# A change to a kernel

A Trainium2 kernel in Tile for eight cores. Each change is traced through the code before it is run; then its result is given, and at the end why.

## The inputs

From the reference program:

~~~python
kernel_name = 'mk_macaron_d1_jaxref_r4_d84acc'
~~~

The reference program's inputs, by name, type and shape, before any split over the cores:

~~~text
L0_attn_u: bfloat16 [2, 2048, 512]
L0_attn_W_in: bfloat16 [1160, 512]
L0_attn_conv_w: bfloat16 [640, 1, 4]
L0_attn_conv_b: bfloat16 [640]
L0_attn_W_out: bfloat16 [512, 512]
L0_attn_A_log: bfloat16 [8]
L0_attn_D_param: bfloat16 [8]
L0_attn_dt_bias: bfloat16 [8]
L0_ffn_W_up: bfloat16 [2048, 512]
L0_ffn_W_gate: bfloat16 [2048, 512]
L0_ffn_W_down: bfloat16 [512, 2048]
~~~

## The kernel

This version passes the check below.

~~~python
from contextlib import ExitStack
import ml_dtypes
import numpy as np
import concourse.bass as bass
from concourse import mybir
from concourse.libnrt import PhysicalAddress, get_dma_mask_from_physical, logical_to_physical_core_id
F32 = mybir.dt.float32
BF = mybir.dt.bfloat16
HF = mybir.dt.float16
ALU = mybir.AluOpType
ACTF = mybir.ActivationFunctionType
AX = mybir.AxisListType
GROUP = [list(range(8))]
LN_EPS = 1e-5
Q_EPS = 1e-8
def input_shard_spec():
    eight = ("core_a", "core_b", "hbm")
    return {
        "L0_attn_u": (None, eight, None),
        "L0_ffn_W_up": (eight, None),
        "L0_ffn_W_gate": (eight, None),
        "L0_attn_W_in": (eight, None),
        "L0_attn_W_out": (eight, None),
    }
def _tables():
    bf = ml_dtypes.bfloat16
    k, m = np.meshgrid(np.arange(128), np.arange(128), indexing="ij")
    triu = (k <= m).astype(np.float32)
    tril = (k > m).astype(np.float32)
    ones = np.ones((128, 128), np.float32)
    dupb = (k == m % 64).astype(np.float32)
    dupc = (k == 64 + m % 64).astype(np.float32)
    c16 = np.concatenate([tril, triu, ones], axis=1).astype(np.float16)
    cbf = np.concatenate([triu, dupb, dupc], axis=1).astype(bf)
    trep = np.repeat(triu[:, :, None], 16, axis=2).reshape(128, 2048).astype(np.float16)
    hot = np.zeros((16, 2, 4, 128), np.float32)
    for blk in range(2):
        for q in range(4):
            for h in range(2):
                hot[blk * 8 + 2 * q + h, blk, q, h * 64:h * 64 + 64] = 1.0
    hot = hot.reshape(16, 1024).astype(bf)
    per_core = np.zeros((8, 80), np.float32)
    for r in range(8):
        if r > 0:
            per_core[r, r - 1] = 1.0
        for s in range(8):
            per_core[r, 72 + s] = 0.0 if s < r else -1e30
            for u in range(8):
                per_core[r, 8 + s * 8 + u] = 1.0 if s < u < r else 0.0
    return c16, cbf, trep, hot, per_core
def kernel(tc, ins, outs):
    nc = tc.nc
    out = outs[0]
    c16_np, cbf_np, trep_np, hot_np, core_np = _tables()
    c16_d = nc.inline_tensor(c16_np, name="c16_table")
    cbf_d = nc.inline_tensor(cbf_np, name="cbf_table")
    trep_d = nc.inline_tensor(trep_np, name="trep_table")
    hot_d = nc.inline_tensor(hot_np, name="hot_table")
    core_d = nc.inline_tensor(core_np, name="core_table")
    def after(late, early):
        tc.add_manual_dep(late.ins, early.ins.name,
                          mybir.DependencyInfo(mybir.DependencyClass.Sync, mybir.DependencyReason.DATA), reason="order")
    def bc(ap, shape):
        return ap.to_broadcast(shape)
    es = ExitStack()
    with es:
        sb = es.enter_context(tc.sbuf_pool(name="persist", bufs=1))
        wk = es.enter_context(tc.sbuf_pool(name="work", bufs=3))
        w1 = es.enter_context(tc.sbuf_pool(name="work1", bufs=1))
        wk3 = es.enter_context(tc.sbuf_pool(name="work3", bufs=3))
        es.enter_context(tc.manual_schedule(engines={mybir.EngineType.PE, mybir.EngineType.Activation, mybir.EngineType.DVE, mybir.EngineType.Pool}))
        pu = es.enter_context(tc.psum_pool(name="pu", bufs=3))
        pm = es.enter_context(tc.psum_pool(name="pm", bufs=3))
        py = es.enter_context(tc.psum_pool(name="py", bufs=2))
        wu = sb.tile([128, 2, 512], BF, name="wu")
        wg = sb.tile([128, 2, 512], BF, name="wg")
        wd = sb.tile([128, 4, 8, 32], BF, name="wd")
        x0 = [sb.tile([128, 2, 512], BF, name=f"x0_{b}") for b in range(2)]
        idb_t = sb.tile([128, 128], BF, name="idb")
        idb = idb_t[:]
        u_in = ins["L0_attn_u"]
        nc.sync.dma_start(out=wu[:], in_=ins["L0_ffn_W_up"][:, :].rearrange("(t p) d -> p t d", p=128))
        nc.gpsimd.memset(idb, 0.0)
        nc.gpsimd.affine_select(out=idb, in_=idb, compare_op=ALU.not_equal, fill=1.0, base=0, pattern=[[-1, 128]], channel_multiplier=1)
        nc.sync.dma_start(out=wg[:], in_=ins["L0_ffn_W_gate"][:, :].rearrange("(t p) d -> p t d", p=128))
        nc.sync.dma_start(out=x0[0][:], in_=u_in[0].rearrange("(t p) d -> p t d", p=128))
        nc.sync.dma_start(out=x0[1][:], in_=u_in[1].rearrange("(t p) d -> p t d", p=128))
        w_in = ins["L0_attn_W_in"]
        wi = w1.tile([128, 2, 512], BF, name="wi", tag="AR")
        wo = w1.tile([64, 512], BF, name="wo", tag="Ed")
        nc.sync.dma_start(out=wi[:, 0, :], in_=w_in[0:128, :])
        nc.sync.dma_start(out=wi[0:18, 1, :], in_=w_in[127:145, :])
        nc.sync.dma_start(out=wo[:], in_=ins["L0_attn_W_out"][:, :])
        pid = nc.sync.partition_id()
        neg_half = sb.tile([128, 1], F32, name="neg_half")
        nc.gpsimd.memset(neg_half[:], -0.5)
        mean32 = sb.tile([128, 128], F32, name="mean32")
        nc.gpsimd.memset(mean32[:], 2.0 ** -20)
        onesr = sb.tile([1, 256], BF, name="onesr")
        nc.gpsimd.memset(onesr[:], 1.0)
        SBS = [[sb.tile([128, 4, 128], BF, name=f"SBS{b}{c}") for c in range(2)] for b in range(2)]
        for t in SBS[0] + SBS[1]:
            nc.gpsimd.memset(t[:], 0.0)
        part = sb.tile([128, 8], F32, name="part")
        part2 = sb.tile([128, 8], F32, name="part2")
        nc.vector.memset(part[:], 0.0)
        nc.vector.memset(part2[:], 0.0)
        warm = sb.tile([128, 1], F32, name="warm")
        nc.scalar.activation(out=warm[:], in_=neg_half[:], func=ACTF.Silu)
        mm = nc.tensor.matmul
        def ln_stats(src, ti):
            st = wk3.tile([128, 6], F32, name="ln_st")
            mv = wk3.tile([128, 2], F32, name="ln_mv")
            rs = wk3.tile([128, 1], F32, name="ln_rs")
            nc.vector.bn_stats(st[:], src[:, ti, :])
            nc.vector.bn_aggr(mv[:], st[:])
            nc.vector.tensor_scalar(out=rs[:], in0=mv[:, 1:2], scalar1=LN_EPS, scalar2=None, op0=ALU.add)
            nc.gpsimd.tensor_tensor(out=rs[:], in0=rs[:], in1=neg_half[:], op=ALU.pow)
            return mv, rs
        def ln_norm(src, ti, stats):
            mv, rs = stats
            xn = wk3.tile([128, 512], BF, name="ln_xn")
            nc.vector.tensor_scalar(out=xn[:], in0=src[:, ti, :], scalar1=mv[:, 0:1], scalar2=rs[:],
                                    op0=ALU.subtract, op1=ALU.mult)
            return xn
        def ln_T(xn, ti, xnT):
            ps = pm.tile([128, 4, 128], BF, name="ps_m")
            for k in range(4):
                nc.tensor.transpose(ps[:, k, :], xn[:, k * 128:(k + 1) * 128], idb)
            nc.scalar.copy(out=xnT[:, :, ti * 128:(ti + 1) * 128], in_=ps[:])
        def ln_both(src):
            stats = [ln_stats(src, ti) for ti in range(2)]
            return [ln_norm(src, ti, stats[ti]) for ti in range(2)]
        W = [sb.tile([128, 8, 32, 8], BF, name=f"W{j}") for j in range(8)]
        DT = [sb.tile([128, 8, 512], BF, name=f"DT{a}") for a in range(2)]
        scl = sb.tile([128, 4], F32, name="scl")
        cout = sb.tile([128, 1], F32, name="cout")
        class Ffn:
            def __init__(self, xT, res, dst, hook=None, mid=None):
                self.xT, self.res, self.dst, self.hook, self.mid = xT, res, dst, hook, mid
                self.h = wk.tile([128, 16, 256], BF, name="h")
                self.todo = [(self.up, i) for i in range(16)] + [(self.down, i) for i in range(8)]
                self.pending = None
            def up(self, i):
                j, a = i // 2, i % 2
                ps = pu.tile([128, 2, 256], F32, name="ps_u")
                for g in range(2):
                    for k in range(4):
                        mm(ps[:, g, :], lhsT=W[j][:].rearrange("p r i m -> p (r i) m")[:, 128 * a:128 * a + 128, 4 * g + k],
                           rhs=self.xT[:, k, :], start=(k == 0), stop=(k == 3))
                def epi():
                    sl = wk3.tile([128, 256], BF, name="sl")
                    nc.scalar.activation(out=sl[:], in_=ps[:, 0, :], func=ACTF.Silu, scale=scl[:, 0:1])
                    nc.vector.tensor_tensor(out=self.h[:, i, :], in0=sl[:], in1=ps[:, 1, :], op=ALU.mult)
                return epi
            def down(self, i):
                ti, part4 = i // 4, i % 4
                if part4 == 0:
                    self.ps = pu.tile([128, 512], F32, name="ps_u")
                ps = self.ps
                for n in range(4 * part4, 4 * part4 + 4):
                    a, j = n // 8, n % 8
                    mm(ps[:], lhsT=self.h[:, 2 * j + a, ti * 128:(ti + 1) * 128], rhs=DT[a][:, j, :], start=(n == 0), stop=(n == 15))
                if part4 < 3:
                    return None
                def epi():
                    if ti == 1 and self.mid:
                        self.mid()
                    nc.vector.scalar_tensor_tensor(out=self.dst[:, ti, :], in0=ps[:], scalar=cout[:], in1=self.res[:, ti, :],
                                                   op0=ALU.mult, op1=ALU.add)
                    if self.hook:
                        self.hook(ti)
                return epi
            def flush(self):
                if self.pending:
                    self.pending()
                    self.pending = None
            def fill(self, n):
                for _ in range(n):
                    if not self.todo:
                        break
                    f, i = self.todo.pop(0)
                    if (f == self.down and i == 0):
                        self.flush()
                    new = f(i)
                    self.flush()
                    self.pending = new
        wiS = sb.tile([128, 145, 4], BF, name="wiS")
        woS = sb.tile([128, 4, 64], BF, name="woS")
        WI = sb.tile([128, 8, 145, 4], BF, name="WI")
        WO = sb.tile([128, 8, 4, 64], BF, name="WO")
        WIv = WI[:].rearrange("p r i k -> p (r i) k")
        cwb = sb.tile([128, 5, 4], BF, name="cwb")
        cbr = sb.tile([1, 896], BF, name="cbr")
        hv = sb.tile([128, 3, 8], BF, name="hv")
        core = sb.tile([128, 80], F32, name="core")
        c16 = sb.tile([128, 384], HF, name="c16")
        cbf = sb.tile([128, 384], BF, name="cbf")
        trep = sb.tile([128, 128, 16], HF, name="trep")
        hot = sb.tile([16, 2, 4, 128], BF, name="hot")
        conv_b = ins["L0_attn_conv_b"]
        def row(ap):
            return ap.rearrange("(o f) -> o f", o=1)
        early = [
            (cwb[:], ins["L0_attn_conv_w"][:, :, :].rearrange("(f p) o j -> p f (o j)", p=128)),
            (hv[:, 0, :], ins["L0_attn_A_log"][:].partition_broadcast(128)),
            (hv[:, 1, :], ins["L0_attn_dt_bias"][:].partition_broadcast(128)),
            (hv[:, 2, :], ins["L0_attn_D_param"][:].partition_broadcast(128)),
            (cbf[:], cbf_d[:, :]),
        ]
        recp = sb.tile([128, 8, 8], F32, name="recp")
        recp2 = sb.tile([128, 8, 8], F32, name="recp2")
        thr = sb.tile([128, 4], F32, name="thr")
        nthr = sb.tile([128, 4], F32, name="nthr")
        sd = sb.tile([128, 3], F32, name="sd")
        junk = w1.tile([128, 1024], BF, name="junk", tag="Mm")
        for w, col, cut in ((wu, 0, 384), (wg, 2, 464)):
            flat = w[:].rearrange("p t d -> p (t d)")
            nc.vector.tensor_reduce(out=part[:, col:col + 1], in_=flat[:, 0:cut], axis=AX.X, op=ALU.add, apply_absolute_value=True)
            nc.scalar.activation(out=junk[:, cut:1024], in_=flat[:, cut:1024], func=ACTF.Abs, accum_out=part[:, col + 1:col + 2])
        xnT = [sb.tile([128, 4, 256], BF, name=f"xnT{b}") for b in range(2)]
        qt = [sb.tile([128, 32, 8], BF, name=f"q{j}") for j in range(8)]
        qd = [sb.tile([128, 512], BF, name=f"qd{a}") for a in range(2)]
        x1 = [sb.tile([128, 2, 512], F32, name=f"x1_{b}") for b in range(2)]
        x2 = x1
        x3 = [sb.tile([128, 2, 512], BF, name=f"x3_{b}") for b in range(2)]
        x1stats = {}
        def hook1(b):
            def f(ti):
                x1stats[b, ti] = ln_stats(x1[b], ti)
            def mid():
                ln_T(ln_norm(x1[b], 0, x1stats[b, 0]), 0, xmTs[b])
            return f, mid
        F10 = Ffn(xnT[0], x0[0], x1[0], *hook1(0))
        def warm_up(n):
            ps = pu.tile([128, 512], F32, name="ps_u")
            for _ in range(n):
                mm(ps[:], lhsT=idb, rhs=wu[:, 0, :], start=True, stop=True)
        shared = [recp[:], recp2[:], WI[:], WO[:]] + [t[:] for t in W] + [t[:] for t in DT]
        pw = [py.tile([128, 8, 4, 32], BF, name="ps_y") for _ in range(2)]
        for w, p in ((wu, pw[0]), (wg, pw[1])):
            for t in range(2):
                for k in range(4):
                    nc.tensor.transpose(p[:, 4 * t:4 * t + 4, k, :], w[:, t, k * 128:(k + 1) * 128], idb)
        with tc.collective(replica_groups=GROUP, shared_outs=shared, sems=14) as cc:
            sems = list(cc.sems)
            def gather(dst, src, sem, pattern):
                n = cc.remote_dma_broadcast_einops(dst, src, remote_sem=sems[sem], repeat=pattern)
                cc.wait_inc(sems[sem], n, acquire=[dst])
            gather(recp[:], part[:], 0, "R p f -> S p R f")
            stats0 = [ln_stats(x0[0], 0)]
            pwS = [w1.tile([128, 8, 4, 32], BF, name="pwS", tag=("rec", "snd_")[g]) for g in range(2)]
            for t in range(2):
                for g in range(2):
                    nc.scalar.copy(out=pwS[g][:, 4 * t:4 * t + 4], in_=pw[g][:, 4 * t:4 * t + 4])
            warm_up(2)
            ps0 = pm.tile([128, 64], F32, name="ps_m")
            mm(ps0[:], lhsT=mean32[:], rhs=recp[:].rearrange("p r k -> p (r k)"), start=True, stop=True)
            ps = pm.tile([128, 4, 146], BF, name="ps_m")
            for k in range(4):
                nc.tensor.transpose(ps[:, k, 0:128], wi[:, 0, k * 128:(k + 1) * 128], idb)
                nc.tensor.transpose(ps[:, k, 128:146], wi[0:18, 1, k * 128:(k + 1) * 128], idb[0:18, 0:18])
            nc.scalar.copy(out=wiS[:, 0:128, :], in_=ps[:, :, 0:128].rearrange("p k i -> p i k"))
            nc.scalar.copy(out=wiS[:, 128:145, :], in_=ps[:, :, 129:146].rearrange("p k i -> p i k"))
            ps = pm.tile([128, 4, 64], BF, name="ps_m")
            for k in range(4):
                nc.tensor.transpose(ps[:, k, :], wo[:, k * 128:(k + 1) * 128], idb[0:64, 0:64])
            nc.scalar.copy(out=woS[:], in_=ps[:])
            warm_up(3)
            nc.vector.tensor_reduce(out=scl[:], in_=ps0[:].rearrange("p (r g k) -> p g r k", r=8, k=2), axis=AX.XY, op=ALU.add)
            nc.vector.tensor_scalar(out=nthr[:], in0=scl[:], scalar1=Q_EPS, scalar2=-0.5, op0=ALU.add, op1=ALU.mult)
            nc.vector.tensor_scalar(out=thr[:], in0=scl[:], scalar1=Q_EPS, scalar2=0.5, op0=ALU.add, op1=ALU.mult)
            below = {}
            def below_of(j0, j1):
                for g in range(2):
                    a = w1.tile([128, j1 - j0, 4, 32], BF, name="qa", tag=("Ch", "xw")[g])
                    nc.vector.tensor_scalar(out=a[:], in0=pwS[g][:, j0:j1], scalar1=nthr[:, g:g + 1], scalar2=None, op0=ALU.is_lt)
                    for j in range(j0, j1):
                        below[g, j] = a[:, j - j0]
            def piece(j):
                for g in range(2):
                    last = nc.vector.scalar_tensor_tensor(out=qt[j][:, :, 4 * g:4 * g + 4].rearrange("p i k -> p k i"), in0=pwS[g][:, j],
                                                          scalar=thr[:, g:g + 1], in1=below[g, j], op0=ALU.is_gt, op1=ALU.subtract)
                gather(W[j][:], qt[j][:], 1 + j, "R p i m -> S p R i m")
                return last
            below_of(0, 1)
            piece(0)
            xn = [ln_norm(x0[0], 0, stats0[0])]
            stats0.append(ln_stats(x0[0], 1))
            ln_T(xn[0], 0, xnT[0])
            xn.append(ln_norm(x0[0], 1, stats0[1]))
            warm_up(2)
            ln_T(xn[1], 1, xnT[0])
            warm_up(1)
            below_of(1, 2)
            q1_done = piece(1)
            wd_v = ins["L0_ffn_W_down"][:, :].rearrange("(k p) (c j i) -> j k p c i", p=128, j=8, i=32)[bass.ds(pid, 1)]
            for k in range(4):
                after(nc.sync.dma_start(out=wd[:, k], in_=wd_v[:, k].rearrange("o p c i -> (o p) c i")), q1_done)
            nc.vector.tensor_scalar(out=scl[:], in0=scl[:], scalar1=Q_EPS, scalar2=None, op0=ALU.add)
            below_of(2, 4)
            piece(2)
            F10.fill(1)
            piece(3)
            below_of(4, 8)
            F10.fill(1)
            piece(4)
            F10.fill(1)
            wd_flat = wd[:].rearrange("p k c i -> p (k c i)")
            piece(5)
            F10.fill(1)
            nc.scalar.activation(out=junk[:, 0:512], in_=wd_flat[:, 0:512], func=ACTF.Abs, accum_out=part2[:, 0:1])
            F10.fill(1)
            nc.scalar.activation(out=junk[:, 512:1024], in_=wd_flat[:, 512:1024], func=ACTF.Abs, accum_out=part2[:, 1:2])
            gather(recp2[:], part2[:], 9, "R p f -> S p R f")
            piece(6)
            F10.fill(1)
            q7_done = piece(7)
            for dst, src in early:
                after(nc.sync.dma_start(out=dst, in_=src), q7_done)
            F10.fill(2)
            ps0 = pm.tile([128, 64], F32, name="ps_m")
            mm(ps0[:], lhsT=mean32[:], rhs=recp2[:].rearrange("p r k -> p (r k)"), start=True, stop=True)
            pwd = py.tile([128, 2, 512], BF, name="ps_y")
            for a in range(2):
                for k in range(4):
                    nc.tensor.transpose(pwd[:, a, k * 128:(k + 1) * 128], wd[:, k, 4 * a:4 * a + 4, :].rearrange("p c i -> p (c i)"), idb)
            nc.vector.tensor_reduce(out=sd[:, 0:1], in_=ps0[:], axis=AX.X, op=ALU.add)
            nc.vector.tensor_scalar(out=sd[:, 1:2], in0=sd[:, 0:1], scalar1=Q_EPS, scalar2=-0.5, op0=ALU.add, op1=ALU.mult)
            nc.vector.tensor_scalar(out=sd[:, 2:3], in0=sd[:, 0:1], scalar1=Q_EPS, scalar2=0.5, op0=ALU.add, op1=ALU.mult)
            nc.vector.tensor_tensor(out=cout[:], in0=scl[:, 1:2], in1=sd[:, 2:3], op=ALU.mult)
            F10.fill(1)
            t = []
            for a in range(2):
                t.append(w1.tile([128, 512], BF, name="qa4", tag=("Ch", "xw")[a]))
                nc.vector.tensor_scalar(out=t[a][:], in0=pwd[:, a, :], scalar1=sd[:, 1:2], scalar2=None, op0=ALU.is_lt)
            for a in range(2):
                last_q = nc.vector.scalar_tensor_tensor(out=qd[a][:], in0=pwd[:, a, :], scalar=sd[:, 2:3], in1=t[a][:],
                                                        op0=ALU.is_gt, op1=ALU.subtract)
                gather(DT[a][:], qd[a][:], 10 + a, "R p d -> S p R d")
                F10.fill(1)
            gather(WI[:], wiS[:], 12, "R p i k -> S p R i k")
            gather(WO[:], woS[:], 13, "R p f d -> S p R f d")
        F10.fill(2)
        stats0 = [ln_stats(x0[1], 0)]
        F10.fill(1)
        stats0.append(ln_stats(x0[1], 1))
        F10.fill(1)
        xn = [ln_norm(x0[1], ti, stats0[ti]) for ti in range(2)]
        F10.fill(2)
        late = [
            (cbr[:, 0:640], row(conv_b[:])),
            (cbr[:, 640:704], row(conv_b[512:576])),
            (cbr[:, 704:768], row(conv_b[512:576])),
            (cbr[:, 768:832], row(conv_b[576:640])),
            (cbr[:, 832:896], row(conv_b[576:640])),
            (core[:], core_d[bass.ds(pid, 1), :].rearrange("o k -> (o k)").partition_broadcast(128)),
            (c16[:], c16_d[:, :]),
            (trep[:], trep_d[:, :].rearrange("p (t c) -> p t c", c=16)),
            (hot[:], hot_d[:, :].rearrange("p (b q m) -> p b q m", b=2, q=4)),
        ]
        for dst, src in late:
            after(nc.sync.dma_start(out=dst, in_=src), last_q)
        triub, dupb, dupc = (cbf[:, i * 128:(i + 1) * 128] for i in range(3))
        tril16, triu16, ones16 = (c16[:, i * 128:(i + 1) * 128] for i in range(3))
        A2 = sb.tile([128, 2, 8], F32, name="A2")
        dtb = sb.tile([128, 2, 8], F32, name="dtb")
        dg = sb.tile([128, 20, 128], BF, name="dg")
        dgB = sb.tile([128, 4, 128], BF, name="dgB")
        dgC = sb.tile([128, 4, 128], BF, name="dgC")
        DI = sb.tile([128, 8, 128], BF, name="DI")
        cwf = cwb[:].rearrange("p f j -> p (f j)")
        for i in range(0, 20, 4):
            nc.gpsimd.tensor_tensor(out=dg[:, i:i + 4, :], in0=bc(idb.unsqueeze(1), [128, 4, 128]),
                                    in1=bc(cwf[:, i:i + 4].unsqueeze(2), [128, 4, 128]), op=ALU.mult)
        nc.gpsimd.tensor_tensor(out=dgB[:], in0=bc(dupb.unsqueeze(1), [128, 4, 128]),
                                in1=bc(cwf[:, 16:20].unsqueeze(2), [128, 4, 128]), op=ALU.mult)
        nc.gpsimd.tensor_tensor(out=dgC[:], in0=bc(dupc.unsqueeze(1), [128, 4, 128]),
                                in1=bc(cwf[:, 16:20].unsqueeze(2), [128, 4, 128]), op=ALU.mult)
        nc.gpsimd.tensor_tensor(out=DI[:], in0=bc(idb.unsqueeze(1), [128, 8, 128]),
                                in1=bc(hv[:, 2, :].unsqueeze(2), [128, 8, 128]), op=ALU.mult)
        cbc = sb.tile([128, 2], F32, name="cbc")
        halves = [(hh, slice(hh * 64, hh * 64 + 64)) for hh in range(2)]
        xmTs = [w1.tile([128, 4, 256], BF, name=f"xmT{b}") for b in range(2)]
        F10.fill(2)
        for ti in range(2):
            ln_T(xn[ti], ti, xnT[1])
        F10.fill(24)
        F10.flush()
        for c in range(2):
            nc.scalar.activation(out=A2[:, c, :], in_=hv[:, 0, :], func=ACTF.Exp)
            nc.vector.tensor_copy(out=dtb[:, c, :], in_=hv[:, 1, :])
        nc.vector.tensor_scalar(out=A2[:], in0=A2[:], scalar1=-1.0, scalar2=None, op0=ALU.mult)
        def mixer(b, fill, stats, lead):
            xmT = xmTs[b]
            xn = ln_norm(x1[b], 1, stats[b, 1])
            lead()
            ln_T(xn, 1, xmT)
            fill(1)
            psd = pm.tile([128, 2, 8], F32, name="ps_m")
            for ti in range(2):
                for k in range(4):
                    mm(psd[:, ti, :], lhsT=xmT[:, k, ti * 128:(ti + 1) * 128], rhs=WIv[:, 1152:1160, k], start=(k == 0), stop=(k == 3))
            dt = w1.tile([128, 2, 8], F32, name="dt")
            nc.vector.tensor_tensor(out=dt[:], in0=psd[:], in1=dtb[:], op=ALU.add)
            nc.scalar.activation(out=dt[:], in_=dt[:], func=ACTF.Softplus)
            av = w1.tile([128, 16], F32, name="av")
            nc.vector.tensor_tensor(out=av[:], in0=dt[:].rearrange("p c h -> p (c h)"),
                                    in1=A2[:].rearrange("p c h -> p (c h)"), op=ALU.mult)
            ah = w1.tile([128, 16], HF, name="ah")
            nc.vector.tensor_scalar(out=ah[:], in0=av[:], scalar1=-30000.0, scalar2=None, op0=ALU.max)
            xr = w1.tile([128, 5, 260], BF, name="xr")
            AR = w1.tile([128, 128, 16], HF, name="AR", tag="AR")
            def proj(f):
                ps = pm.tile([128, 256], F32, name="ps_m")
                for k in range(4):
                    mm(ps[:], lhsT=WIv[:, 512 + 128 * f:640 + 128 * f, k], rhs=xmT[:, k, :], start=(k == 0), stop=(k == 3))
                nc.scalar.copy(out=xr[:, f, 3:259], in_=ps[:])
            for f in (4, 0, 1, 2):
                proj(f)
            psc = pm.tile([128, 56], F32, name="ps_m")
            a0, a1 = ah[:, 0:8], ah[:, 8:16]
            mm(psc[:, 0:16].rearrange("p (r h) -> p r h", r=2), lhsT=tril16, rhs=bc(a0.unsqueeze(1), [128, 2, 8]), start=True, stop=False)
            mm(psc[:, 16:24], lhsT=tril16, rhs=a1, start=False, stop=False)
            mm(psc[:, 24:40], lhsT=triu16, rhs=ah[:], start=False, stop=False)
            mm(psc[:, 40:56].rearrange("p (r h) -> p r h", r=2), lhsT=ones16, rhs=bc(a0.unsqueeze(1), [128, 2, 8]), start=False, stop=False)
            mm(psc[:, 0:8], lhsT=ones16, rhs=a1, start=False, stop=False)
            mm(psc[:, 40:48], lhsT=ones16, rhs=a1, start=False, stop=True)
            snd1 = w1.tile([128, 24], BF, name="snd1")
            nc.vector.memset(snd1[:, 15:16], 0.0)
            e0 = w1.tile([128, 4], BF, name="e0")
            l0 = w1.tile([128, 4], F32, name="l0")
            for hh, hs in halves:
                nc.vector.tensor_copy(out=snd1[hs, 16:24].bitcast(F32), in_=psc[hs, 40:48].rearrange("p (q h) -> p h q", h=2)[:, hh])
                nc.vector.tensor_copy(out=l0[hs], in_=psc[hs, 48:56].rearrange("p (q h) -> p h q", h=2)[:, hh])
            nc.vector.tensor_tensor(out=AR[:], in0=trep[:], in1=bc(ah[:].unsqueeze(1), [128, 128, 16]), op=ALU.mult)
            proj(3)
            w3 = w1.tile([128, 3, 8], F32, name="w3")
            ecs = w1.tile([128, 16], BF, name="ecs")
            nc.scalar.activation(out=w3[:].rearrange("p c h -> p (c h)"), in_=psc[:, 0:24], func=ACTF.Exp)
            nc.scalar.activation(out=ecs[:], in_=psc[:, 24:40], func=ACTF.Exp)
            nc.scalar.activation(out=e0[:], in_=l0[:], func=ACTF.Exp)
            nc.vector.tensor_copy(out=snd1[:, 0:15].rearrange("p (f j) -> p f j", f=5), in_=xr[:, :, 256:259])
            rec1 = w1.tile([128, 8, 24], BF, name="rec1")
            with tc.collective(replica_groups=GROUP, shared_outs=[rec1[:]], sems=1) as cc:
                n = cc.remote_dma_broadcast_einops(rec1[:], snd1[:], remote_sem=cc.sems[0], repeat="R p f -> S p R f")
                cc.wait_inc(cc.sems[0], n, acquire=[rec1[:]])
            nc.vector.tensor_tensor(out=w3[:, 0:2], in0=w3[:, 0:2], in1=bc(dt[:, 0:1, :], [128, 2, 8]), op=ALU.mult)
            nc.vector.tensor_tensor(out=w3[:, 2:3], in0=w3[:, 2:3], in1=dt[:, 1:2, :], op=ALU.mult)
            sz = w1.tile([128, 4, 256], BF, name="sz")
            psz = []
            for i in range(2):
                ps = pm.tile([128, 2, 256], F32, name="ps_m")
                for f in range(2):
                    for k in range(4):
                        mm(ps[:, f, :], lhsT=WIv[:, 256 * i + 128 * f:256 * i + 128 * f + 128, k], rhs=xmT[:, k, :], start=(k == 0), stop=(k == 3))
                nc.scalar.copy(out=sz[:, 2 * i:2 * i + 2, :], in_=ps[:])
            pse = pm.tile([16, 128], BF, name="ps_m")
            nc.tensor.transpose(pse[:], ecs[:], idb)
            ecT = w1.tile([16, 128], BF, name="ecT")
            nc.vector.tensor_copy(out=ecT[:], in_=pse[:])
            hm = w1.tile([128, 15, 8], F32, name="hm")
            nc.vector.tensor_tensor(out=hm[:], in0=rec1[:, :, 0:15].rearrange("p r f -> p f r"),
                                    in1=bc(core[:, 0:8].unsqueeze(1), [128, 15, 8]), op=ALU.mult)
            hs3 = w1.tile([128, 15], F32, name="hs3")
            nc.vector.tensor_reduce(out=hs3[:], in_=hm[:], axis=AX.X, op=ALU.add)
            nc.vector.tensor_copy(out=xr[:, :, 0:3], in_=hs3[:].rearrange("p (f j) -> p f j", f=5))
            Ed = w1.tile([128, 2, 8, 128], BF, name="Ed")
            for g in range(4):
                ps = pm.tile([128, 4, 128], F32, name="ps_m")
                mm(ps[:], lhsT=tril16, rhs=AR[:, :, 4 * g:4 * g + 4].rearrange("p t c -> p c t"), start=True, stop=True)
                nc.scalar.activation(out=Ed[:, g // 2, (g % 2) * 4:(g % 2) * 4 + 4, :], in_=ps[:], func=ACTF.Exp)
            lT = rec1[:].rearrange("p s f -> p (s f)").bitcast(F32).rearrange("p (s f) -> p s f", s=8)[:, :, 8:12]
            tw = w1.tile([128, 8, 4, 8], F32, name="tw")
            nc.vector.tensor_tensor(out=tw[:], in0=bc(core[:, 8:72].rearrange("p (s u) -> p s u", s=8).unsqueeze(2), [128, 8, 4, 8]),
                                    in1=bc(lT.rearrange("p u q -> p q u").unsqueeze(1), [128, 8, 4, 8]), op=ALU.mult)
            lw = w1.tile([128, 8, 4], F32, name="lw")
            nc.vector.tensor_reduce(out=lw[:], in_=tw[:], axis=AX.X, op=ALU.add)
            nc.vector.tensor_tensor(out=lw[:], in0=lw[:], in1=bc(core[:, 72:80].unsqueeze(2), [128, 8, 4]), op=ALU.add)
            lwb = w1.tile([128, 8, 4], BF, name="lwb")
            nc.scalar.activation(out=lwb[:], in_=lw[:], func=ACTF.Exp)
            fill(1)
            xt = w1.tile([128, 2, 512], BF, name="xt")
            xv = xt[:].rearrange("p c (h d) -> p c h d", d=64)
            Bt = w1.tile([128, 2, 128], BF, name="Bt")
            bcf = w1.tile([128, 2, 256], BF, name="bcf")
            xw = w1.tile([128, 3, 512], BF, name="xw")
            xdt = w1.tile([128, 2, 8, 64], BF, name="xdt")
            def weigh(i, c):
                nc.vector.tensor_tensor(out=xw[:, i].rearrange("p (h d) -> p h d", d=64), in0=xv[:, c],
                                        in1=bc(w3[:, i, :].unsqueeze(2), [128, 8, 64]), op=ALU.mult)
            for c in range(2):
                ps = pm.tile([128, 512], F32, name="ps_m")
                mm(ps[:], lhsT=onesr[:, 0:128], rhs=cbr[:, 0:512], start=True, stop=False)
                for f in range(4):
                    for j in range(4):
                        mm(ps[:, f * 128:(f + 1) * 128], lhsT=xr[:, f, c * 128 + j:c * 128 + j + 128], rhs=dg[:, 4 * f + j, :],
                           start=False, stop=(f == 3 and j == 3))
                nc.scalar.activation(out=xt[:, c, :], in_=ps[:], func=ACTF.Silu)
                weigh(2 * c, c)
                nc.gpsimd.tensor_tensor(out=xdt[:, c], in0=xv[:, c], in1=bc(dt[:, c, :].unsqueeze(2), [128, 8, 64]), op=ALU.mult)
                if c == 0:
                    ps = pm.tile([128, 2, 128], F32, name="ps_m")
                    for c_ in range(2):
                        mm(ps[:, c_, :], lhsT=onesr[:, 0:128], rhs=cbr[:, 640:768], start=True, stop=False)
                        for j in range(4):
                            mm(ps[:, c_, :], lhsT=xr[:, 4, c_ * 128 + j:c_ * 128 + j + 128], rhs=dgB[:, j, :],
                               start=False, stop=(j == 3))
                    nc.scalar.activation(out=Bt[:], in_=ps[:], func=ACTF.Silu)
            ps = pm.tile([128, 2, 256], F32, name="ps_m")
            for i, dgt in enumerate((dgB, dgC)):
                for j in range(4):
                    mm(ps[:, i, :], lhsT=dgt[:, j, :], rhs=xr[:, 4, j:j + 256], start=(j == 0), stop=(j == 3))
                nc.scalar.activation(out=bcf[:, i, :], in_=ps[:, i, :], func=ACTF.Silu, bias=cbc[:, i:i + 1])
            Cd = bcf[:, 1, :]
            fill(1)
            snd = w1.tile([128, 64, 4], BF, name="snd")
            ps = pm.tile([128, 512], F32, name="ps_m")
            mm(ps[:], lhsT=Bt[:, 0, :], rhs=xw[:, 0, :], start=True, stop=False)
            mm(ps[:], lhsT=Bt[:, 1, :], rhs=xw[:, 2, :], start=False, stop=True)
            psv = ps[:].rearrange("p (q h d) -> p h d q", h=2, d=64)
            nc.vector.tensor_copy(out=snd[0:64], in_=psv[0:64, 0])
            nc.scalar.copy(out=snd[64:128], in_=psv[64:128, 1])
            nc.scalar.activation(out=sz[:], in_=sz[:], func=ACTF.Silu)
            rec = w1.tile([128, 8, 256], BF, name="rec")
            with tc.collective(replica_groups=GROUP, shared_outs=[rec[:]], sems=1) as cc:
                n = cc.remote_dma_broadcast_einops(rec[:], snd[:].rearrange("p d q -> p (d q)"), remote_sem=cc.sems[0],
                                                   repeat="R p f -> S p R f")
                cc.wait_inc(cc.sems[0], n, acquire=[rec[:]])
            weigh(1, 0)
            Gm = w1.tile([128, 2, 128], BF, name="Gm")
            Mm = w1.tile([128, 2, 8, 128], BF, name="Mm")
            ps = pm.tile([128, 2, 128], F32, name="ps_m")
            for c in range(2):
                cslc = slice(c * 128, c * 128 + 128)
                mm(ps[:, c, :], lhsT=bcf[0:64, 0, cslc], rhs=bcf[0:64, 1, cslc], start=True, stop=True)
            nc.vector.tensor_tensor(out=Gm[:], in0=ps[:], in1=bc(triub.unsqueeze(1), [128, 2, 128]), op=ALU.mult)
            fill(1)
            ps = pm.tile([128, 512], F32, name="ps_m")
            mm(ps[:], lhsT=Bt[:, 0, :], rhs=xw[:, 1, :], start=True, stop=True)
            P1 = w1.tile([128, 64, 4], F32, name="P1")
            psv = ps[:].rearrange("p (q h d) -> p h d q", h=2, d=64)
            for hh, hs in halves:
                nc.scalar.copy(out=P1[hs], in_=psv[hs, hh])
            for c in range(2):
                nc.vector.tensor_tensor(out=Mm[:, c], in0=Ed[:, c], in1=bc(Gm[:, c, :].unsqueeze(1), [128, 8, 128]), op=ALU.mult)
            Ch = w1.tile([128, 2, 4, 128], BF, name="Ch")
            for c in range(2):
                ps = pm.tile([128, 4, 128], F32, name="ps_m")
                for q in range(4):
                    mm(ps[:, q, :], lhsT=hot[:, c, q, :], rhs=ecT[:], start=True, stop=True)
                nc.vector.tensor_tensor(out=Ch[:, c], in0=ps[:],
                                        in1=bc(Cd[:, c * 128:c * 128 + 128].unsqueeze(1), [128, 4, 128]), op=ALU.mult)
            fill(2)
            yq = []
            for i in range(2):
                ps = py.tile([128, 2, 256], F32, name="ps_y")
                for qq in range(2):
                    q = 2 * i + qq
                    for c in range(2):
                        for hh, hs in halves:
                            mm(ps[hs, qq, c * 128:(c + 1) * 128], lhsT=xv[:, c, 2 * q + hh, :], rhs=DI[:, 2 * q + hh, :],
                               start=(qq == 0 and c == 0), stop=False)
                            mm(ps[hs, qq, c * 128:(c + 1) * 128], lhsT=xdt[:, c, 2 * q + hh, :], rhs=Mm[:, c, 2 * q + hh, :],
                               start=False, stop=False)
                yq.append(ps)
                fill(1)
            ts = w1.tile([128, 8, 64, 4], BF, name="ts", tag="Mm")
            nc.vector.tensor_tensor(out=ts[:], in0=rec[:].rearrange("p s (d q) -> p s d q", q=4),
                                    in1=bc(lwb[:].unsqueeze(2), [128, 8, 64, 4]), op=ALU.mult)
            t4 = w1.tile([128, 4, 64, 4], BF, name="t4", tag="xw")
            nc.vector.tensor_tensor(out=t4[:], in0=ts[:, 0:4], in1=ts[:, 4:8], op=ALU.add)
            fill(1)
            t2 = w1.tile([128, 2, 64, 4], BF, name="t2")
            nc.vector.tensor_tensor(out=t2[:], in0=t4[:, 0:2], in1=t4[:, 2:4], op=ALU.add)
            Si = w1.tile([128, 64, 4], BF, name="Si")
            nc.vector.tensor_tensor(out=Si[:], in0=t2[:, 0], in1=t2[:, 1], op=ALU.add)
            S1 = w1.tile([128, 64, 4], BF, name="S1")
            nc.vector.tensor_tensor(out=S1[:], in0=Si[:], in1=bc(e0[:].unsqueeze(1), [128, 64, 4]), op=ALU.mult)
            for hh, hs in halves:
                nc.scalar.copy(out=SBS[b][0][hs, :, hh * 64:hh * 64 + 64], in_=Si[hs].rearrange("p d q -> p q d"))
                nc.vector.tensor_tensor(out=SBS[b][1][hs, :, hh * 64:hh * 64 + 64], in0=S1[hs].rearrange("p d q -> p q d"),
                                        in1=P1[hs].rearrange("p d q -> p q d"), op=ALU.add)
            fill(2)
            yg = w1.tile([128, 4, 256], BF, name="yg")
            for i in range(2):
                for qq in range(2):
                    q = 2 * i + qq
                    for c in range(2):
                        mm(yq[i][:, qq, c * 128:(c + 1) * 128], lhsT=SBS[b][c][:, q, :], rhs=Ch[:, c, q, :],
                           start=False, stop=(qq == 1 and c == 1))
                nc.vector.tensor_tensor(out=yg[:, 2 * i:2 * i + 2, :], in0=yq[i][:], in1=sz[:, 2 * i:2 * i + 2, :], op=ALU.mult)
            fill(1)
            x2stats = []
            for ti in range(2):
                ps = pu.tile([128, 512], F32, name="ps_u")
                for f in range(4):
                    mm(ps[:], lhsT=yg[:, f, ti * 128:(ti + 1) * 128], rhs=WO[:, :, f, :], start=(f == 0), stop=(f == 3))
                nc.vector.tensor_tensor(out=x2[b][:, ti, :], in0=ps[:], in1=x1[b][:, ti, :], op=ALU.add)
                x2stats.append(ln_stats(x2[b], ti))
                fill(1)
            def finish():
                for ti in range(2):
                    ln_T(ln_norm(x2[b], ti, x2stats[ti]), ti, xfT[b])
            return finish
        def emit_out(b, ti):
            ev = wk.tile([128, 8, 512], BF, name="ev", tag="h")
            with tc.collective(replica_groups=GROUP, shared_outs=[ev[:]], sems=1) as cc:
                n = cc.remote_dma_broadcast_einops(ev[:], x3[b][:, ti, :], remote_sem=cc.sems[0], repeat="R p f -> S p R f")
                cc.wait_inc(cc.sems[0], n, acquire=[ev[:]])
            nc.sync.dma_start(out=out[b].rearrange("(r t p) d -> t p r d", r=8, t=2)[ti], in_=ev[:])
        xfT = [sb.tile([128, 4, 256], BF, name=f"xfT{b}") for b in range(2)]
        F11 = Ffn(xnT[1], x0[1], x1[1], *hook1(1))
        def lead0():
            ps = pm.tile([128, 2], F32, name="ps_m")
            for i in range(2):
                mm(ps[:, i:i + 1], lhsT=cbr[:, 640 + 128 * i:768 + 128 * i], rhs=onesr[:, 0:1], start=True, stop=True)
            nc.vector.tensor_copy(out=cbc[:], in_=ps[:])
            F11.fill(3)
        finish = mixer(0, F11.fill, x1stats, lead0)
        F11.fill(2)
        finish()
        F11.fill(24)
        F11.flush()
        F20 = Ffn(xfT[0], x2[0], x3[0], lambda ti: emit_out(0, ti))
        finish = mixer(1, F20.fill, x1stats, lambda: F20.fill(3))
        F20.fill(2)
        finish()
        F20.fill(24)
        F20.flush()
        class LastFfn(Ffn):
            def down(self, i):
                ti, half, part2 = i // 4, (i // 2) % 2, i % 2
                cs = slice(half * 256, half * 256 + 256)
                if part2 == 0:
                    self.ps = pu.tile([128, 256], F32, name="ps_u")
                ps = self.ps
                for n in range(8 * part2, 8 * part2 + 8):
                    a, j = n // 8, n % 8
                    mm(ps[:], lhsT=self.h[:, 2 * j + a, ti * 128:(ti + 1) * 128], rhs=DT[a][:, j, cs], start=(n == 0), stop=(n == 15))
                if part2 == 0:
                    return None
                def epi():
                    nc.vector.scalar_tensor_tensor(out=self.dst[:, ti, cs], in0=ps[:], scalar=cout[:], in1=self.res[:, ti, cs],
                                                   op0=ALU.mult, op1=ALU.add)
                    self.hook(ti, half)
                return epi
        evs = {}
        def to_rank0(ti, half):
            cs = slice(half * 256, half * 256 + 256)
            ev = evs[ti]
            dst = ev[:, :, cs]
            sem = cc.sems[2 * ti + half]
            for arm in tc.SwitchCoreId([mybir.EngineType.Pool], n=512):
                rank = arm.logical % 8
                first = arm.logical - rank
                def phys(r):
                    return logical_to_physical_core_id(first + r, arm.node_id_4)
                to = PhysicalAddress.from_phys(phys(0), node_id=arm.node_id_4)
                cc.remote_dma(ev[:, rank, cs], x3[1][:, ti, cs], remote_sem=sem, pid=to.pnc, routing_id=to.rid,
                              dma_engine_mask=get_dma_mask_from_physical(arm.pa.phys, to.phys))
                if rank == 0:
                    n = sum(bin(get_dma_mask_from_physical(phys(r), to.phys)).count("1") for r in range(8))
                    cc.wait_inc(sem, n, acquire=[dst])
            nc.sync.dma_start(out=out[1].rearrange("(r t p) d -> t p r d", r=8, t=2)[ti][:, :, cs], in_=dst)
        F21 = LastFfn(xfT[1], x2[1], x3[1], to_rank0)
        F21.fill(8)
        for ti in range(2):
            evs[ti] = wk.tile([128, 8, 512], BF, name="ev", tag="h")
            nc.gpsimd.memset(evs[ti][:], 0.0)
        F21.fill(8)
        with tc.collective(replica_groups=GROUP, shared_outs=[evs[0][:], evs[1][:]], sems=4) as cc:
            F21.fill(24)
            F21.flush()
~~~

## The check

Each version is built for the chip and then run in the instruction-level simulator with its race detector on. The run must end, and the outputs must be finite and agree with the reference within bounds. A version can fail by a data race, a semaphore race, a deadlock, NaN or inf, wrong values, a read of memory that it has not written, or a refusal by the build. The simulator fills memory that was never written with NaN and refuses most reads of bytes that still belong to an earlier tile. Tile gives a tile its slot at its first write; tiles of one tag take their slots in the order in which the code first writes them, while other ready work may be reordered; a deadlock over slots is found when the kernel is built. The race detector takes semaphore waits and drains, with what follows from them, as order. Queue order serves between TensorE's matmuls and transposes, except in the row-tile case below; on another engine it does not order a compute instruction's write after an earlier compute instruction's read, whatever the distance. It also counts as data races, when nothing orders them, two engines on one PSUM bank and 32-partition quadrant, reads included; two matmuls from different row tiles of one tiling mode into one bank and quadrant; and two Pool instructions in which different Q7 cores both read or both write the same 16 partitions, the cores being counted from each operand's start partition. A wait on an engine's compute instruction covers its earlier compute instructions. Most reads of SBUF or PSUM bytes last written under another tensor's name are refused, padding included.

## Change 1, to the kernel above

~~~diff
--- before.py
+++ after.py
@@ -92,19 +92,22 @@
         nc.sync.dma_start(out=wi[0:18, 1, :], in_=w_in[127:145, :])
         nc.sync.dma_start(out=wo[:], in_=ins["L0_attn_W_out"][:, :])
         pid = nc.sync.partition_id()
+        wd_v = ins["L0_ffn_W_down"][:, :].rearrange("(k p) (c j i) -> j k p c i", p=128, j=8, i=32)[bass.ds(pid, 1)]
+        for k in range(4):
+            nc.sync.dma_start(out=wd[:, k], in_=wd_v[:, k].rearrange("o p c i -> (o p) c i"))
         neg_half = sb.tile([128, 1], F32, name="neg_half")
         nc.gpsimd.memset(neg_half[:], -0.5)
         mean32 = sb.tile([128, 128], F32, name="mean32")
-        nc.gpsimd.memset(mean32[:], 2.0 ** -20)
+        nc.gpsimd.memset(mean32[:], 2.0 ** -21)
         onesr = sb.tile([1, 256], BF, name="onesr")
         nc.gpsimd.memset(onesr[:], 1.0)
         SBS = [[sb.tile([128, 4, 128], BF, name=f"SBS{b}{c}") for c in range(2)] for b in range(2)]
         for t in SBS[0] + SBS[1]:
             nc.gpsimd.memset(t[:], 0.0)
-        part = sb.tile([128, 8], F32, name="part")
-        part2 = sb.tile([128, 8], F32, name="part2")
-        nc.vector.memset(part[:], 0.0)
-        nc.vector.memset(part2[:], 0.0)
+        part = sb.tile([128, 2, 3], F32, name="part")
+        part2 = sb.tile([128, 3], F32, name="part2")
+        nc.vector.memset(part[:, :, 2], Q_EPS * 2.0 ** 10)
+        nc.vector.memset(part2[:, 2:3], Q_EPS * 2.0 ** 10)
         warm = sb.tile([128, 1], F32, name="warm")
         nc.scalar.activation(out=warm[:], in_=neg_half[:], func=ACTF.Silu)
         mm = nc.tensor.matmul
@@ -133,7 +136,7 @@
             return [ln_norm(src, ti, stats[ti]) for ti in range(2)]
         W = [sb.tile([128, 8, 32, 8], BF, name=f"W{j}") for j in range(8)]
         DT = [sb.tile([128, 8, 512], BF, name=f"DT{a}") for a in range(2)]
-        scl = sb.tile([128, 4], F32, name="scl")
+        scl = sb.tile([128, 2], F32, name="scl")
         cout = sb.tile([128, 1], F32, name="cout")
         class Ffn:
             def __init__(self, xT, res, dst, hook=None, mid=None):
@@ -208,16 +211,15 @@
             (hv[:, 2, :], ins["L0_attn_D_param"][:].partition_broadcast(128)),
             (cbf[:], cbf_d[:, :]),
         ]
-        recp = sb.tile([128, 8, 8], F32, name="recp")
-        recp2 = sb.tile([128, 8, 8], F32, name="recp2")
-        thr = sb.tile([128, 4], F32, name="thr")
-        nthr = sb.tile([128, 4], F32, name="nthr")
-        sd = sb.tile([128, 3], F32, name="sd")
+        recp = sb.tile([128, 8, 6], F32, name="recp")
+        recp2 = sb.tile([128, 8, 3], F32, name="recp2")
+        thr = sb.tile([128, 2], F32, name="thr")
+        sd = sb.tile([128, 1], F32, name="sd")
         junk = w1.tile([128, 1024], BF, name="junk", tag="Mm")
-        for w, col, cut in ((wu, 0, 384), (wg, 2, 464)):
+        for w, g, cut in ((wu, 0, 384), (wg, 1, 464)):
             flat = w[:].rearrange("p t d -> p (t d)")
-            nc.vector.tensor_reduce(out=part[:, col:col + 1], in_=flat[:, 0:cut], axis=AX.X, op=ALU.add, apply_absolute_value=True)
-            nc.scalar.activation(out=junk[:, cut:1024], in_=flat[:, cut:1024], func=ACTF.Abs, accum_out=part[:, col + 1:col + 2])
+            nc.vector.tensor_reduce(out=part[:, g, 0:1], in_=flat[:, 0:cut], axis=AX.X, op=ALU.add, apply_absolute_value=True)
+            nc.scalar.activation(out=junk[:, cut:1024], in_=flat[:, cut:1024], func=ACTF.Abs, accum_out=part[:, g, 1:2])
         xnT = [sb.tile([128, 4, 256], BF, name=f"xnT{b}") for b in range(2)]
         qt = [sb.tile([128, 32, 8], BF, name=f"q{j}") for j in range(8)]
         qd = [sb.tile([128, 512], BF, name=f"qd{a}") for a in range(2)]
@@ -247,14 +249,22 @@
             def gather(dst, src, sem, pattern):
                 n = cc.remote_dma_broadcast_einops(dst, src, remote_sem=sems[sem], repeat=pattern)
                 cc.wait_inc(sems[sem], n, acquire=[dst])
-            gather(recp[:], part[:], 0, "R p f -> S p R f")
+            gather(recp[:], part[:].rearrange("p g k -> p (g k)"), 0, "R p f -> S p R f")
             stats0 = [ln_stats(x0[0], 0)]
             pwS = [w1.tile([128, 8, 4, 32], BF, name="pwS", tag=("rec", "snd_")[g]) for g in range(2)]
-            for t in range(2):
+            def to_sbuf(t):
                 for g in range(2):
                     nc.scalar.copy(out=pwS[g][:, 4 * t:4 * t + 4], in_=pw[g][:, 4 * t:4 * t + 4])
+            to_sbuf(0)
+            lsum = sb.tile([128, 4], F32, name="lsum")
+            nc.scalar.activation(out=junk[:, 0:512], in_=x0[0][:, 1, :], func=ACTF.Identity, accum_out=lsum[:, 0:1])
+            nc.gpsimd.tensor_scalar(out=lsum[:, 1:2], in0=lsum[:, 0:1], scalar1=-1.0 / 512, scalar2=None, op0=ALU.mult)
+            nc.scalar.activation(out=junk[:, 0:512], in_=x0[0][:, 1, :], func=ACTF.Square, bias=lsum[:, 1:2], accum_out=lsum[:, 2:3])
+            nc.gpsimd.tensor_scalar(out=lsum[:, 3:4], in0=lsum[:, 2:3], scalar1=1.0 / 512, scalar2=LN_EPS, op0=ALU.mult, op1=ALU.add)
+            nc.gpsimd.tensor_tensor(out=lsum[:, 3:4], in0=lsum[:, 3:4], in1=neg_half[:], op=ALU.pow)
+            to_sbuf(1)
             warm_up(2)
-            ps0 = pm.tile([128, 64], F32, name="ps_m")
+            ps0 = pm.tile([128, 48], F32, name="ps_m")
             mm(ps0[:], lhsT=mean32[:], rhs=recp[:].rearrange("p r k -> p (r k)"), start=True, stop=True)
             ps = pm.tile([128, 4, 146], BF, name="ps_m")
             for k in range(4):
@@ -267,14 +277,12 @@
                 nc.tensor.transpose(ps[:, k, :], wo[:, k * 128:(k + 1) * 128], idb[0:64, 0:64])
             nc.scalar.copy(out=woS[:], in_=ps[:])
             warm_up(3)
-            nc.vector.tensor_reduce(out=scl[:], in_=ps0[:].rearrange("p (r g k) -> p g r k", r=8, k=2), axis=AX.XY, op=ALU.add)
-            nc.vector.tensor_scalar(out=nthr[:], in0=scl[:], scalar1=Q_EPS, scalar2=-0.5, op0=ALU.add, op1=ALU.mult)
-            nc.vector.tensor_scalar(out=thr[:], in0=scl[:], scalar1=Q_EPS, scalar2=0.5, op0=ALU.add, op1=ALU.mult)
+            nc.vector.tensor_reduce(out=thr[:], in_=ps0[:].rearrange("p (r g k) -> p g r k", r=8, k=3), axis=AX.XY, op=ALU.add)
             below = {}
             def below_of(j0, j1):
                 for g in range(2):
                     a = w1.tile([128, j1 - j0, 4, 32], BF, name="qa", tag=("Ch", "xw")[g])
-                    nc.vector.tensor_scalar(out=a[:], in0=pwS[g][:, j0:j1], scalar1=nthr[:, g:g + 1], scalar2=None, op0=ALU.is_lt)
+                    nc.vector.tensor_scalar(out=a[:], in0=pwS[g][:, j0:j1], scalar1=thr[:, g:g + 1], scalar2=0.0, op0=ALU.add, op1=ALU.is_lt)
                     for j in range(j0, j1):
                         below[g, j] = a[:, j - j0]
             def piece(j):
@@ -286,18 +294,14 @@
             below_of(0, 1)
             piece(0)
             xn = [ln_norm(x0[0], 0, stats0[0])]
-            stats0.append(ln_stats(x0[0], 1))
             ln_T(xn[0], 0, xnT[0])
-            xn.append(ln_norm(x0[0], 1, stats0[1]))
-            warm_up(2)
+            xn.append(wk3.tile([128, 512], BF, name="ln_xn"))
+            nc.vector.tensor_scalar(out=xn[1][:], in0=x0[0][:, 1, :], scalar1=lsum[:, 1:2], scalar2=lsum[:, 3:4], op0=ALU.add, op1=ALU.mult)
             ln_T(xn[1], 1, xnT[0])
             warm_up(1)
             below_of(1, 2)
-            q1_done = piece(1)
-            wd_v = ins["L0_ffn_W_down"][:, :].rearrange("(k p) (c j i) -> j k p c i", p=128, j=8, i=32)[bass.ds(pid, 1)]
-            for k in range(4):
-                after(nc.sync.dma_start(out=wd[:, k], in_=wd_v[:, k].rearrange("o p c i -> (o p) c i")), q1_done)
-            nc.vector.tensor_scalar(out=scl[:], in0=scl[:], scalar1=Q_EPS, scalar2=None, op0=ALU.add)
+            piece(1)
+            nc.vector.tensor_scalar(out=scl[:], in0=thr[:], scalar1=2.0, scalar2=None, op0=ALU.mult)
             below_of(2, 4)
             piece(2)
             F10.fill(1)
@@ -319,23 +323,21 @@
             for dst, src in early:
                 after(nc.sync.dma_start(out=dst, in_=src), q7_done)
             F10.fill(2)
-            ps0 = pm.tile([128, 64], F32, name="ps_m")
+            ps0 = pm.tile([128, 24], F32, name="ps_m")
             mm(ps0[:], lhsT=mean32[:], rhs=recp2[:].rearrange("p r k -> p (r k)"), start=True, stop=True)
             pwd = py.tile([128, 2, 512], BF, name="ps_y")
             for a in range(2):
                 for k in range(4):
                     nc.tensor.transpose(pwd[:, a, k * 128:(k + 1) * 128], wd[:, k, 4 * a:4 * a + 4, :].rearrange("p c i -> p (c i)"), idb)
-            nc.vector.tensor_reduce(out=sd[:, 0:1], in_=ps0[:], axis=AX.X, op=ALU.add)
-            nc.vector.tensor_scalar(out=sd[:, 1:2], in0=sd[:, 0:1], scalar1=Q_EPS, scalar2=-0.5, op0=ALU.add, op1=ALU.mult)
-            nc.vector.tensor_scalar(out=sd[:, 2:3], in0=sd[:, 0:1], scalar1=Q_EPS, scalar2=0.5, op0=ALU.add, op1=ALU.mult)
-            nc.vector.tensor_tensor(out=cout[:], in0=scl[:, 1:2], in1=sd[:, 2:3], op=ALU.mult)
+            nc.vector.tensor_reduce(out=sd[:], in_=ps0[:], axis=AX.X, op=ALU.add)
+            nc.vector.tensor_tensor(out=cout[:], in0=scl[:, 1:2], in1=sd[:], op=ALU.mult)
             F10.fill(1)
             t = []
             for a in range(2):
                 t.append(w1.tile([128, 512], BF, name="qa4", tag=("Ch", "xw")[a]))
-                nc.vector.tensor_scalar(out=t[a][:], in0=pwd[:, a, :], scalar1=sd[:, 1:2], scalar2=None, op0=ALU.is_lt)
+                nc.vector.tensor_scalar(out=t[a][:], in0=pwd[:, a, :], scalar1=sd[:], scalar2=0.0, op0=ALU.add, op1=ALU.is_lt)
             for a in range(2):
-                last_q = nc.vector.scalar_tensor_tensor(out=qd[a][:], in0=pwd[:, a, :], scalar=sd[:, 2:3], in1=t[a][:],
+                last_q = nc.vector.scalar_tensor_tensor(out=qd[a][:], in0=pwd[:, a, :], scalar=sd[:], in1=t[a][:],
                                                         op0=ALU.is_gt, op1=ALU.subtract)
                 gather(DT[a][:], qd[a][:], 10 + a, "R p d -> S p R d")
                 F10.fill(1)
~~~

### Trace

1. The diff, hunk by hunk.
 - Hunk 1: the four `wd` loads move up behind `pid` and lose their `after`. `mean32` is halved to 2^-21. `part` becomes [128,2,3] and `part2` [128,3], and only column 2 of each is memset.
 - Hunk 2: `scl` narrows to [128,2].
 - Hunk 3: `recp` is [128,8,6], `recp2` [128,8,3], `thr` [128,2], `sd` [128,1]; `nthr` goes. The abs sums write `part[:, g, 0:1]` and `part[:, g, 1:2]`.
 - Hunk 4: the gather source is flattened, the `pwS` copies are split, and a new `lsum` computes the statistics of `x0[0]` row tile 1 on Activation and Pool. `ps0` is [128,48].
 - Hunk 5: `thr` comes straight from the reduce, and `is_lt` becomes add then `is_lt` 0.
 - Hunk 6: one `ln_stats` and one `warm_up(2)` go; `xn[1]` is made from `lsum`; `scl` is twice `thr`.
 - Hunk 7: the same reform for `sd` and `cout`.

2. The early `wd` loads. The view uses `bass.ds(pid, 1)`, and `pid = nc.sync.partition_id()` stands on the line before, on the issuing engine. The target `wd[:, k]` for k = 0..3 is a persist tile with a slot of its own and no earlier user. Readers are `wd_flat[:, 0:512]`, `wd_flat[:, 512:1024]` and the `pwd` transposes, all later in the code. The removed `after` was an order against `q1_done`, which touches `qt[1]` and not `wd`; it protected no bytes. Semaphores from load to reader come from the tracked access to `wd`. No other use of `q1_done` remains. Closed.

3. Does every byte of `part` have a writer before the gather? Columns per g: 0 by `tensor_reduce`, 1 by `accum_out`, 2 by `memset(part[:, :, 2], ...)`. With g = 0 and 1 that is all six. For `part2`, columns 0 and 1 come from the two Abs activations and column 2 from the memset, so all three are written before `gather(recp2[:], part2[:], 9, ...)`. The zero memset under the accumulator columns is gone. The Trainium skill's ScalarE tables page has the results summed along the free dim in the engine's own accumulator, and the vector page describes an accumulator output as a read of that accumulator written to its place, with no input. The old bytes are not an addend. Closed.

4. The constants. Per matrix there are 8 × 128 × 1024 = 2^20 elements, so 2^-21 gives half the mean. The constant column adds 128 × 8 = 2^10 entries of `Q_EPS * 2^10`, so 2^20 × Q_EPS; times 2^-21 that is Q_EPS/2. So `thr` = (mean + eps)/2, the old `thr`. `scl` = 2 × `thr` = mean + eps, the old value after its `Q_EPS` add. For `wd` the same count holds, `sd` = (mean + eps)/2, and `cout` = `scl[:, 1:2]` × `sd`, as before. `mean32` has only these two matmuls as readers. Rounding differs in the last fp32 bits against bf16 weights, so a flipped quantum would need a grid point within about 1e-7 relative of the threshold; unlikely.

5. Shapes. The gather writes `recp[p, r, 0:6]` from a [128,6] source, 24 bytes a row; `recp2` rows are 12 bytes, each at a 4-byte multiple. The matmul has 48 moving columns into [128,48] fp32, 192 bytes of one bank. `"p (r g k) -> p g r k"` with r=8, k=3 gives g = 48/24 = 2, and index 6r + 3g + k agrees with the flattened `part`. The reduce over XY gives [128,2]. The second has 24 columns reduced over X into [128,1]. The numbers agree.

6. The compare. `(w + thr) < 0` is `w < -thr`: the sum is fp32 and its sign is exact. Then `(w > thr) - below` still gives -1, 0 or 1. Operands: one fp32 [128,1] pointer and a fp32 immediate, legal on VectorE; for `pwd` the only tensor input is PSUM and the output SBUF. Closed.

7. The new statistics. Activation Identity sums `x0[0][:, 1, :]` to `lsum[:, 0:1]`; Pool writes -mean to column 1; Activation Square with that bias sums (x - mean)^2 to column 2; Pool computes sum/512 + 1e-5, then pow -0.5 in place on column 3. Then `(x + (-mean)) * rs` on VectorE is the old normalisation. Each column is written before it is read: 0 → 1 → 2 → 3. All `lsum` bytes are SBUF, so Pool may touch them; `neg_half` was filled at the start. The accumulator is fp32, while the bf16 `junk` is never read.

8. Do the two consecutive Pool instructions on column 3 race? The Trainium skill's GPSIMD page warns that consecutive Pool instructions are no barrier between cores. Here every operand starts at partition 0 and spans 128 partitions, so core k rereads its own 16. The read after write on `lsum` is also a tracked access, for which a wait is made. `junk[:, 0:512]` overlaps the Abs output `junk[:, 384:1024]`; both writers are Activation and the overlap is tracked the same way.

9. Can the Activation–Pool ping-pong hang under the manual order? Activation order: Abs, Abs, two copies of `to_sbuf(0)`, Identity, Square, two copies. Pool order: gather 0 with any wait there, pow for `stats0[0]`, then the three `lsum` instructions. Gather 0 needs every core's `part`, made by Abs and `tensor_reduce`, which stand before all of this. The pow needs VectorE's `bn_stats`, which needs only the load of `x0[0]`. Identity needs no Pool result, Pool's first instruction needs Identity, Square needs that, and the next Pool pair needs Square. `to_sbuf(0)` needs the transposes of `pw`, issued before the collective. No arrow runs backwards, and PE's later `ps_m` work meets copies behind Square that only wait. Closed by `to_sbuf(0)` preceding Identity and nothing in the Pool chain needing `to_sbuf(1)`.

10. Slots. `ps_m`: ps0, the `wi` tile, the `wo` tile, then `ln_T`; the fourth waits for the `thr` reduce on VectorE, which needs only PE's matmul. `ps_u` loses one warm tile, whose PE writes nobody read. `ln_xn` still gets one tile per normalisation under the same name, with three slots. `ln_st`, `ln_mv`, `ln_rs` each lose one tile. `pw` is freed after `to_sbuf(1)`, before `pwd`. Space shrinks: `recp`, `recp2`, `thr`, `sd` and `nthr` give back more than `lsum`'s 16 bytes.

11. PSUM banks: `pw` tiles are 8 × 4 × 32 × 2 = 2048 bytes, one bank each, written by PE and then read only by Activation; splitting the copies adds no second reader. `scl` is written after `piece(1)` and first read in the epilogue of the first `F10.fill`, later in order. The `stats0` list is rebuilt before its index 1 is used again.

12. Weighing. No certain fault appears. The riskiest new access is Pool's `tensor_scalar` chain on `lsum`, fed by `accum_out`; it closes on the column order of step 7 and the tracked waits. What is left is whether the builder takes Pool `tensor_scalar` and 12-byte broadcast rows, on which no printed line objects. Forecast: passes.

Verdict before the run: it passes the check (chance of passing: 86 in 100).

### Result

The version passed the check.

## Why change 1 passed

A near version deadlocked:

~~~text
concourse.bass_interp.DeadlockException: Deadlock detected!
Tile ljunk_247 (needed by I-248, InstActivation from kernel.py::261) is waiting for a slot of tag 'Mm' of pool 'work1' (bufs=1); all of that tag's slots are held by junk_190.
If the tiles on a line above must be live at the same time, raise bufs= for their tag or give some of them another tag.
Core 0, ins I-249, InstTensorScalarPtr from kernel.py::262 deadlocked waiting for instruction I-248, InstActivation from kernel.py::261 to complete in instruction I-249
Core 0, ins I-250, InstActivation from kernel.py::263 deadlocked waiting for instruction I-249, InstTensorScalarPtr from kernel.py::262 to complete in instruction I-250
[cut]
~~~

From that version to this one:

~~~diff
--- before.py
+++ after.py
@@ -258,8 +258,7 @@
             to_sbuf(0)
             lsum = sb.tile([128, 4], F32, name="lsum")
-            ljunk = w1.tile([128, 512], BF, name="ljunk", tag="Mm")
-            nc.scalar.activation(out=ljunk[:], in_=x0[0][:, 1, :], func=ACTF.Identity, accum_out=lsum[:, 0:1])
+            nc.scalar.activation(out=junk[:, 0:512], in_=x0[0][:, 1, :], func=ACTF.Identity, accum_out=lsum[:, 0:1])
             nc.gpsimd.tensor_scalar(out=lsum[:, 1:2], in0=lsum[:, 0:1], scalar1=-1.0 / 512, scalar2=None, op0=ALU.mult)
-            nc.scalar.activation(out=ljunk[:], in_=x0[0][:, 1, :], func=ACTF.Square, bias=lsum[:, 1:2], accum_out=lsum[:, 2:3])
+            nc.scalar.activation(out=junk[:, 0:512], in_=x0[0][:, 1, :], func=ACTF.Square, bias=lsum[:, 1:2], accum_out=lsum[:, 2:3])
             nc.gpsimd.tensor_scalar(out=lsum[:, 3:4], in0=lsum[:, 2:3], scalar1=1.0 / 512, scalar2=LN_EPS, op0=ALU.mult, op1=ALU.add)
             nc.gpsimd.tensor_tensor(out=lsum[:, 3:4], in0=lsum[:, 3:4], in1=neg_half[:], op=ALU.pow)
~~~

The place most easily broken is the scratch output of the two added Activation statistics. This version writes it to `junk[:, 0:512]`, a tile that already holds the single slot of tag "Mm" in `work1`, so no new slot is needed. The results that matter go to `lsum` through `accum_out`; `junk` is never read.

The near version differs only in allocating `ljunk` with `tag="Mm"`. Its message says `ljunk_247`, needed by I-248, waits while the tag's slots (bufs=1) "are held by junk_190". The code shows why that slot could not come free: `junk` is written again by the two later activations on `wd_flat`, which fill `part2`, and Activation is under `manual_schedule`. I-248 stood ahead of those writes and waited for their tile's release. I-249 and I-250 waited behind it in the chain.

The rule, from the message and code: a tile holds its only slot until its last use, so another tile of that tag cannot be first written earlier on the same ordered engine. In the passing kernel, `Mm` and `ts` take the slot only in `mixer`, after `junk`'s last write.

The rest holds in the code: the constant column gives 2^10 × Q_EPS × 2^10 × 2^-21 = Q_EPS/2, and every `part` column has a writer. The pass settles nothing about the chip.

The trace in hindsight. The forecast rested on steps 3, 4, 7 and 9: written columns, the recounted constants, the `lsum` chain and the Activation and Pool order. Step 10 lists `ps_m`, `ps_u`, the `ln_` tags and `pw`, but leaves out tag "Mm" with its one slot, the place the near version shows to be fatal. Step 8 saw the `junk` overlap only as two tracked writes and did not ask what a fresh tile there would have done. The result settles, for the build and simulator, step 12's doubt about Pool `tensor_scalar` and the 12-byte rows, and that step 4's rounding stayed within the bounds; step 12's doubt had rested on builder behaviour not printed.

To carry over. When a change adds scratch output under a bufs=1 tag on a manually ordered engine, check whether the tile now holding that tag is used again later on that engine; writing into that same live tile needs no second slot.
